# Group-major layout for the DRAM table of per-step pair data, with its staging buffer, stores and loads

A Trainium2 kernel in raw Bass, reviewed for correctness before it was run.

## The reference

~~~python
import numpy as np
import jax
import jax.numpy as jnp
def _softmax(x, axis=-1):
    return jax.nn.softmax(x, axis=axis)
def _gelu(x):
    return jax.nn.gelu(x, approximate=True)
def _silu(x):
    return jax.nn.silu(x)
def _sigmoid(x):
    return jax.nn.sigmoid(x)
def _layernorm(x, axis=-1, eps=1e-05):
    m = jnp.mean(x, axis=axis, keepdims=True)
    v = jnp.var(x, axis=axis, keepdims=True)
    return (x - m) / jnp.sqrt(v + eps)
def _scatter_add(tgt, idx, src, axis=0):
    return tgt.at[idx].add(src)
def _segment_sum(src, seg, n):
    return jax.ops.segment_sum(src, seg, n)
kernel_name = 'mk_gnn_resnorm_d4_gnn_r8_6271f7'
def setup_inputs(seed: int=0):
    np.random.seed(seed)
    _w = jnp.asarray
    def _rec_inputs():
        import jax
        import jax.numpy as jnp
        _gk = jax.random.key(seed)
        x = -0.0005121 + 1.001 * jax.random.normal(jax.random.fold_in(_gk, 1), (6250, 64), jnp.float32)
        src = jax.random.randint(jax.random.fold_in(_gk, 2), (200000,), 0, 6250, jnp.int32)
        dst = jax.random.randint(jax.random.fold_in(_gk, 3), (200000,), 0, 6250, jnp.int32)
        _o = jnp.argsort(dst, stable=True)
        src = src[_o]
        dst = dst[_o]
        edge_attr_16 = 0.000254156 + 0.999948 * jax.random.normal(jax.random.fold_in(_gk, 12), (200000, 16), jnp.float32)
        edge_attr_32 = 0.000216709 + 1.00012 * jax.random.normal(jax.random.fold_in(_gk, 13), (200000, 32), jnp.float32)
        edge_weight = jax.random.uniform(jax.random.fold_in(_gk, 15), (200000,), jnp.float32, 0.0, 1)
        return (x, src, dst, edge_attr_16, edge_attr_32, edge_weight)
    x, src, dst, edge_attr_16, edge_attr_32, edge_weight = _rec_inputs()
    def _L0_gnn_setup():
        import jax, jax.numpy as jnp
        import numpy as np
        N, E, F, FE, L = (6250, 100000, 64, 16, 2)
        AVG_DEG_LOG = float(np.log(17.0))
        EPS_STD = 1e-05
        EPS_BN = 1e-05
        def _pna_layer(x, src, dst, edge_attr, We, be, Wp, bp, Wo, bo, Wl, bl, g, b):
            n = x.shape[0]
            e = edge_attr @ We.T + be
            m = jnp.concatenate([x[dst], x[src], e], axis=-1) @ Wp.T + bp
            ones = jnp.ones((m.shape[0],), x.dtype)
            cnt = jax.ops.segment_sum(ones, dst, n)
            ssum = jax.ops.segment_sum(m, dst, n)
            denom = jnp.maximum(cnt, 1.0)[:, None]
            mean = ssum / denom
            mean_sq = jax.ops.segment_sum(m * m, dst, n) / denom
            std = jnp.sqrt(jnp.maximum(mean_sq - mean * mean, 0.0) + EPS_STD)
            mn = jax.ops.segment_min(m, dst, n)
            mn = jnp.where(jnp.isfinite(mn), mn, 0.0)
            mx = jax.ops.segment_max(m, dst, n)
            mx = jnp.where(jnp.isfinite(mx), mx, 0.0)
            agg = jnp.concatenate([mean, mn, mx, std, ssum], axis=-1)
            deg = jnp.maximum(cnt, 1.0)[:, None]
            amp = jnp.log(deg + 1.0) / AVG_DEG_LOG
            att = AVG_DEG_LOG / jnp.log(deg + 1.0)
            out = jnp.concatenate([agg, agg * amp, agg * att], axis=-1)
            out = jnp.concatenate([x, out], axis=-1) @ Wo.T + bo
            out = out @ Wl.T + bl
            mu = out.mean(axis=0)
            var = out.var(axis=0)
            out = (out - mu) / jnp.sqrt(var + EPS_BN) * g + b
            return jax.nn.relu(out)
        key = jax.random.key(seed)
        ks = jax.random.split(key, 13)
        s = 0.05
        return {'x': jax.random.normal(ks[0], (N, F), jnp.float32), 'edge_index': jax.random.randint(ks[1], (2, E), 0, N, dtype=jnp.int32), 'edge_attr': jax.random.normal(ks[2], (E, FE), jnp.float32), 'W_edge': s * jax.random.normal(ks[3], (L, F, FE), jnp.float32), 'b_edge': s * jax.random.normal(ks[4], (L, F), jnp.float32), 'W_pre': s * jax.random.normal(ks[5], (L, F, 3 * F), jnp.float32), 'b_pre': s * jax.random.normal(ks[6], (L, F), jnp.float32), 'W_post': s * jax.random.normal(ks[7], (L, F, 16 * F), jnp.float32), 'b_post': s * jax.random.normal(ks[8], (L, F), jnp.float32), 'W_lin': s * jax.random.normal(ks[9], (L, F, F), jnp.float32), 'b_lin': s * jax.random.normal(ks[10], (L, F), jnp.float32), 'bn_gamma': jnp.ones((L, F), jnp.float32), 'bn_beta': jnp.zeros((L, F), jnp.float32)}
    _L0_gnn_all = _L0_gnn_setup()
    _L0_gnn_in = {k: v for k, v in _L0_gnn_all.items() if k in ('W_edge', 'b_edge', 'W_pre', 'b_pre', 'W_post', 'b_post', 'W_lin', 'b_lin', 'bn_gamma', 'bn_beta')}
    del _L0_gnn_all
    def _L1_gnn_setup():
        import jax, jax.numpy as jnp
        import numpy as np
        N_NODES = 12500
        N_EDGES = 200000
        D_FEAT = 64
        key = jax.random.key(seed)
        k_seq, k_val, k_src, k_dst = jax.random.split(key, 4)
        seq = jax.random.normal(k_seq, (N_NODES, D_FEAT), dtype=jnp.float32)
        edge_val = jax.random.uniform(k_val, (N_EDGES,), dtype=jnp.float32)
        edge_src = jax.random.randint(k_src, (N_EDGES,), 0, N_NODES, dtype=jnp.int32)
        edge_dst = jax.random.randint(k_dst, (N_EDGES,), 0, N_NODES, dtype=jnp.int32)
        return {'seq': seq, 'edge_val': edge_val, 'edge_src': edge_src, 'edge_dst': edge_dst, 'propa_times': 3}
    _L1_gnn_all = _L1_gnn_setup()
    _L1_gnn_in = {k: v for k, v in _L1_gnn_all.items() if k in ()}
    del _L1_gnn_all
    def _L2_gnn_setup():
        import jax, jax.numpy as jnp
        import numpy as np
        N_NODES = 12500
        N_EDGES = 200000
        DIM = 64
        LAYERS = 2
        key = jax.random.key(seed)
        k1, k2, k3, k4 = jax.random.split(key, 4)
        h = jax.random.normal(k1, (N_NODES, DIM), dtype=jnp.float32)
        w = jax.random.uniform(k2, (N_EDGES,), dtype=jnp.float32)
        src = jax.random.randint(k3, (N_EDGES,), 0, N_NODES, dtype=jnp.int32)
        dst = jax.random.randint(k4, (N_EDGES,), 0, N_NODES, dtype=jnp.int32)
        return {'h': h, 'w': w, 'src': src, 'dst': dst}
    _L2_gnn_all = _L2_gnn_setup()
    _L2_gnn_in = {k: v for k, v in _L2_gnn_all.items() if k in ()}
    del _L2_gnn_all
    def _L3_gnn_setup():
        import jax, jax.numpy as jnp
        import numpy as np
        N_NODES = 6250
        N_EDGES = 100000
        D_NODE = 64
        D_EDGE = 32
        D_HID = 128
        def _mlp(x, W1, b1, W2, b2):
            return jax.nn.relu(x @ W1 + b1) @ W2 + b2
        key = jax.random.key(seed)
        ks = jax.random.split(key, 12)
        inp = {'nodes': jax.random.normal(ks[0], (N_NODES, D_NODE), dtype=jnp.float32), 'row': jax.random.randint(ks[1], (N_EDGES,), 0, N_NODES, dtype=jnp.int32), 'col': jax.random.randint(ks[2], (N_EDGES,), 0, N_NODES, dtype=jnp.int32), 'edge_features': jax.random.normal(ks[3], (N_EDGES, D_EDGE), dtype=jnp.float32)}
        d_in_msg = 2 * D_NODE + D_EDGE
        inp['mW1'] = jax.random.normal(ks[4], (d_in_msg, D_HID), dtype=jnp.float32) / np.sqrt(d_in_msg)
        inp['mb1'] = jnp.zeros((D_HID,), dtype=jnp.float32)
        inp['mW2'] = jax.random.normal(ks[5], (D_HID, D_NODE), dtype=jnp.float32) / np.sqrt(D_HID)
        inp['mb2'] = jnp.zeros((D_NODE,), dtype=jnp.float32)
        d_in_upd = 2 * D_NODE
        inp['uW1'] = jax.random.normal(ks[6], (d_in_upd, D_HID), dtype=jnp.float32) / np.sqrt(d_in_upd)
        inp['ub1'] = jnp.zeros((D_HID,), dtype=jnp.float32)
        inp['uW2'] = jax.random.normal(ks[7], (D_HID, D_NODE), dtype=jnp.float32) / np.sqrt(D_HID)
        inp['ub2'] = jnp.zeros((D_NODE,), dtype=jnp.float32)
        return inp
    _L3_gnn_all = _L3_gnn_setup()
    _L3_gnn_in = {k: v for k, v in _L3_gnn_all.items() if k in ('mW1', 'mb1', 'mW2', 'mb2', 'uW1', 'ub1', 'uW2', 'ub2')}
    del _L3_gnn_all
    return {'x': x, 'src': src, 'dst': dst, 'edge_attr_16': edge_attr_16, 'edge_attr_32': edge_attr_32, 'edge_weight': edge_weight, 'L0_gnn_W_edge': _L0_gnn_in['W_edge'], 'L0_gnn_b_edge': _L0_gnn_in['b_edge'], 'L0_gnn_W_pre': _L0_gnn_in['W_pre'], 'L0_gnn_b_pre': _L0_gnn_in['b_pre'], 'L0_gnn_W_post': _L0_gnn_in['W_post'], 'L0_gnn_b_post': _L0_gnn_in['b_post'], 'L0_gnn_W_lin': _L0_gnn_in['W_lin'], 'L0_gnn_b_lin': _L0_gnn_in['b_lin'], 'L0_gnn_bn_gamma': _L0_gnn_in['bn_gamma'], 'L0_gnn_bn_beta': _L0_gnn_in['bn_beta'], 'L3_gnn_mW1': _L3_gnn_in['mW1'], 'L3_gnn_mb1': _L3_gnn_in['mb1'], 'L3_gnn_mW2': _L3_gnn_in['mW2'], 'L3_gnn_mb2': _L3_gnn_in['mb2'], 'L3_gnn_uW1': _L3_gnn_in['uW1'], 'L3_gnn_ub1': _L3_gnn_in['ub1'], 'L3_gnn_uW2': _L3_gnn_in['uW2'], 'L3_gnn_ub2': _L3_gnn_in['ub2']}
def reference(x, src, dst, edge_attr_16, edge_attr_32, edge_weight, L0_gnn_W_edge, L0_gnn_b_edge, L0_gnn_W_pre, L0_gnn_b_pre, L0_gnn_W_post, L0_gnn_b_post, L0_gnn_W_lin, L0_gnn_b_lin, L0_gnn_bn_gamma, L0_gnn_bn_beta, L3_gnn_mW1, L3_gnn_mb1, L3_gnn_mW2, L3_gnn_mb2, L3_gnn_uW1, L3_gnn_ub1, L3_gnn_uW2, L3_gnn_ub2):
    import jax
    import jax.numpy as jnp
    def _L0_gnn_ref(x, edge_index, edge_attr, W_edge, b_edge, W_pre, b_pre, W_post, b_post, W_lin, b_lin, bn_gamma, bn_beta):
        import jax, jax.numpy as jnp
        import numpy as np
        N, E, F, FE, L = (6250, 100000, 64, 16, 2)
        AVG_DEG_LOG = float(np.log(17.0))
        EPS_STD = 1e-05
        EPS_BN = 1e-05
        def _pna_layer(x, src, dst, edge_attr, We, be, Wp, bp, Wo, bo, Wl, bl, g, b):
            n = x.shape[0]
            e = edge_attr @ We.T + be
            m = jnp.concatenate([x[dst], x[src], e], axis=-1) @ Wp.T + bp
            ones = jnp.ones((m.shape[0],), x.dtype)
            cnt = jax.ops.segment_sum(ones, dst, n)
            ssum = jax.ops.segment_sum(m, dst, n)
            denom = jnp.maximum(cnt, 1.0)[:, None]
            mean = ssum / denom
            mean_sq = jax.ops.segment_sum(m * m, dst, n) / denom
            std = jnp.sqrt(jnp.maximum(mean_sq - mean * mean, 0.0) + EPS_STD)
            mn = jax.ops.segment_min(m, dst, n)
            mn = jnp.where(jnp.isfinite(mn), mn, 0.0)
            mx = jax.ops.segment_max(m, dst, n)
            mx = jnp.where(jnp.isfinite(mx), mx, 0.0)
            agg = jnp.concatenate([mean, mn, mx, std, ssum], axis=-1)
            deg = jnp.maximum(cnt, 1.0)[:, None]
            amp = jnp.log(deg + 1.0) / AVG_DEG_LOG
            att = AVG_DEG_LOG / jnp.log(deg + 1.0)
            out = jnp.concatenate([agg, agg * amp, agg * att], axis=-1)
            out = jnp.concatenate([x, out], axis=-1) @ Wo.T + bo
            out = out @ Wl.T + bl
            mu = out.mean(axis=0)
            var = out.var(axis=0)
            out = (out - mu) / jnp.sqrt(var + EPS_BN) * g + b
            return jax.nn.relu(out)
        src, dst = (edge_index[0], edge_index[1])
        for l in range(L):
            x = _pna_layer(x, src, dst, edge_attr, W_edge[l], b_edge[l], W_pre[l], b_pre[l], W_post[l], b_post[l], W_lin[l], b_lin[l], bn_gamma[l], bn_beta[l])
        return x
    def _L1_gnn_ref(seq, edge_val, edge_src, edge_dst, propa_times):
        import jax, jax.numpy as jnp
        import numpy as np
        N_NODES = 12500
        N_EDGES = 200000
        D_FEAT = 64
        n = seq.shape[0]
        for _ in range(propa_times):
            msgs = edge_val[:, None] * seq[edge_src]
            seq = jax.ops.segment_sum(msgs, edge_dst, num_segments=n)
        return seq
    def _L2_gnn_ref(h, w, src, dst):
        import jax, jax.numpy as jnp
        import numpy as np
        N_NODES = 12500
        N_EDGES = 200000
        DIM = 64
        LAYERS = 2
        N = h.shape[0]
        deg = jnp.maximum(jax.ops.segment_sum(w, dst, num_segments=N), 1.0)
        norm = deg[:, None] ** (-0.5)
        embs = [h]
        for _ in range(LAYERS):
            h_norm = h * norm
            m = h_norm[src] * w[:, None]
            neigh_sum = jax.ops.segment_sum(m, dst, num_segments=N)
            h = neigh_sum * norm
            embs.append(h)
        return jnp.mean(jnp.stack(embs, axis=1), axis=1)
    def _L3_gnn_ref(nodes, row, col, edge_features, mW1, mb1, mW2, mb2, uW1, ub1, uW2, ub2):
        import jax, jax.numpy as jnp
        import numpy as np
        N_NODES = 6250
        N_EDGES = 100000
        D_NODE = 64
        D_EDGE = 32
        D_HID = 128
        def _mlp(x, W1, b1, W2, b2):
            return jax.nn.relu(x @ W1 + b1) @ W2 + b2
        msg_in = jnp.concatenate([nodes[row], nodes[col], edge_features], axis=-1)
        messages = _mlp(msg_in, mW1, mb1, mW2, mb2)
        aggregated = jax.ops.segment_sum(messages, col, num_segments=nodes.shape[0])
        upd_in = jnp.concatenate([nodes, aggregated], axis=-1)
        return _mlp(upd_in, uW1, ub1, uW2, ub2)
    edge_index = jnp.stack([src, dst])
    x = _layernorm(x + _L0_gnn_ref(x, edge_index, edge_attr_16, L0_gnn_W_edge, L0_gnn_b_edge, L0_gnn_W_pre, L0_gnn_b_pre, L0_gnn_W_post, L0_gnn_b_post, L0_gnn_W_lin, L0_gnn_b_lin, L0_gnn_bn_gamma, L0_gnn_bn_beta), axis=-1)
    x = _layernorm(x + _L1_gnn_ref(x, edge_weight, src, dst, 3), axis=-1)
    x = _layernorm(x + _L2_gnn_ref(x, edge_weight, src, dst), axis=-1)
    x = _layernorm(x + _L3_gnn_ref(x, src, dst, edge_attr_32, L3_gnn_mW1, L3_gnn_mb1, L3_gnn_mW2, L3_gnn_mb2, L3_gnn_uW1, L3_gnn_ub1, L3_gnn_uW2, L3_gnn_ub2), axis=-1)
    return x
_drawn_inputs = setup_inputs
def setup_inputs(seed=0):
    import zlib
    import numpy as np
    out = dict(_drawn_inputs(seed))
    spreads = {'L0_gnn_bn_gamma': (1.0, 0.2),
     'L0_gnn_bn_beta': (0.0, 0.1),
     'L3_gnn_mb1': (0.0, 0.1),
     'L3_gnn_mb2': (0.0, 0.1),
     'L3_gnn_ub1': (0.0, 0.8),
     'L3_gnn_ub2': (0.0, 0.784)}
    factors = {'edge_attr_16': 8.0,
     'L0_gnn_W_edge': 8.0,
     'L0_gnn_b_edge': 48.824,
     'L0_gnn_b_post': 200.0,
     'L0_gnn_b_lin': 200.0,
     'L0_gnn_b_pre': 33.197}
    for name, (base, spread) in spreads.items():
        noise = np.random.default_rng([zlib.crc32(name.encode()), seed]).standard_normal(out[name].shape)
        drawn = base * np.exp(spread * noise) if base else spread * noise
        out[name] = jnp.asarray(drawn.astype(out[name].dtype))
    for name, factor in factors.items():
        out[name] = (out[name] * factor).astype(out[name].dtype)
    return out
~~~

## The kernel before

This version passed the check below.

Parts that the change does not touch are left out, as marked.

~~~python
import numpy as np
import concourse.bass as bass
from concourse import mybir
from contextlib import ExitStack
N, E, F, FE16, FE32, HID = 6250, 200000, 64, 16, 32, 128
P = 128
NB = -(-N // P)
NP = NB * P
TG = 16
GE = TG * P
NI = -(-E // (2 * GE))
NG = 2 * NI
EP = NG * GE
NT = EP // P
SUB = 4
SE = GE // SUB
ST = TG // SUB
D4 = 4
NGR = NP // D4
GB = P // D4
AW = NB * D4
STEPS = 2 * NG * TG
SG = TG
SC = -(-STEPS // P)
SPARE = TG
BLK = GB * AW
BIG = 1.7e38
AVG = float(np.log(17.0))
EPS = 1e-5
CB = 7
NC4 = -(-NB // 4)
KINDS = ["pna", "pna", "mlp"]
NPASS = len(KINDS)
W_OF = {"pna": 4 * F, "mlp": HID}
assert NT + NGR <= STEPS + 1
def before(per_pass):
    out = [0]
    for kind in KINDS:
        out.append(out[-1] + per_pass[kind])
    return out
LOADS = {"pna": 5, "mlp": 3}
LD0 = before({k: 16 * NI * v for k, v in LOADS.items()})
SCANS = {"pna": 2, "mlp": 1}
SC0 = before({k: NG * SUB * v for k, v in SCANS.items()})
MIDS = {"pna": 4, "mlp": 1}
MD0 = before({k: NG * SUB * v for k, v in MIDS.items()})
ONE0 = before({k: NG * SUB for k in SCANS})
PR0 = before({"pna": NG * SG, "mlp": 0})
SG0 = before({"pna": NG, "mlp": NG})
ST0 = before({k: 16 * NI for k in SCANS})
ER0 = before({k: 16 * NB for k in SCANS})
GT0 = before({k: 16 * NI * ST for k in SCANS})
TC = -(-NT // P)
UR = 2 * NP + P
XT0 = {0: 0, 1: NC4, 2: 2 * NC4}
PJN = {0: NC4, 1: NC4, 2: -(-NB // 2)}
PJ0 = {0: 0, 1: NC4, 2: 2 * NC4}
SQRTS = [("log",)] + [(n, l, c) for l in (0, 1) for n, m in (("agg", NB // CB), ("bn", 1)) for c in range(m)] \
    + [("ln", 0), ("norm",), ("ln", 1), ("ln", 2), ("ln", 3)]
ORD = {s: n + 1 for n, s in enumerate(SQRTS)}
def build(nc, inp, out):
    f32, bf16, i32 = mybir.dt.float32, mybir.dt.bfloat16, mybir.dt.int32
    ALU, ACT, AX = mybir.AluOpType, mybir.ActivationFunctionType, mybir.AxisListType.X
    ctx = ExitStack()
    with ctx:
        def sb(name, shape, dt=f32):
            return ctx.enter_context(nc.sbuf_tensor(name, shape, dt))
        def sem(name):
            return ctx.enter_context(nc.semaphore(name))
        vtab = nc.dram_tensor("vtab", (NP, HID), f32).ap()
        utab = nc.dram_tensor("utab", (UR, HID), f32).ap()
        rank_d = nc.dram_tensor("rank_d", (NG, GE), bf16).ap()
        base_d = nc.dram_tensor("base_d", (TC * P,), i32).ap()
        keep_d = nc.dram_tensor("keep_d", (NG, GE), bf16).ap()
        ends_d = nc.dram_tensor("ends_d", (NGR,), i32).ap()
        step_d = nc.dram_tensor("step_d", (P, 3, SC * P), f32).ap()
        same_d = nc.dram_tensor("same_d", (SC * P + 1,), f32).ap()
        dest_d = nc.dram_tensor("dest_d", (SC * P,), i32).ap()
        group_d = nc.dram_tensor("group_d", ((NGR + SPARE) * P, AW), f32).ap()
        scan_d = {k: nc.dram_tensor(f"scan_{k}", (EP, w), f32).ap() for k, w in W_OF.items()}
        scan_store = {k: v.rearrange("(g p t) w -> g p (t w)", p=P, t=TG) for k, v in scan_d.items()}
        arena = sb("arena", [P, NB * 4 * F])
        ident = sb("ident", [P, P])
        lim_buf = sb("lim_buf", [P, 2 * SE])
        ones = sb("ones", [P, P])
        down = lim_buf[:, 0:P]
        corner = lim_buf[:, P:2 * P]
        sgn = sb("sgn", [P, 1])
        nid = sb("nid", [P, NB])
        valid = sb("valid", [P, NB])
        cnt = sb("cnt", [P, NB])
        nz = sb("nz", [P, NB])
        rden = sb("rden", [P, NB])
        amp = sb("amp", [P, NB])
        att = sb("att", [P, NB])
        norm = sb("norm", [P, NB])
        eidx = sb("eidx", [P, NB], i32)
        cur = sb("cur", [P, NB, F])
        acc = sb("acc", [P, NB, F])
        tmp = sb("tmp", [P, NB, F])
        adst = sb("adst", [P, NB, F])
        xt = sb("xt", [F, NP])
        st1 = sb("st1", [P, NB])
        st2 = sb("st2", [P, NB])
        idx = sb("idx", [P, 2, TG], i32)
        src_all = sb("src_all", [P, NT], i32)
        keep = sb("keep", [P, 2, GE], bf16)
        step_in = sb("step_in", [P, 2, 3, SG])
        same = sb("same", [P, 2, SG])
        attr = sb("attr", [FE32, 2, GE])
        gat = sb("gat", [P, 2 * GE])
        mid = sb("mid", [P, 4 * SE])
        dest = sb("dest", [1, 2, SG], i32)
        stage = sb("stage", [P, 2, 4, AW])
        iota_c = sb("iota_c", [P, AW])
        b2, ub2 = iota_c[:, 0:F], iota_c[:, F:2 * F]
        mu, sd = mid[:, 0:F], mid[:, F:2 * F]
        ints = lim_buf[:, 2 * P:1024].bitcast(i32)
# ... lines 119 to 139 left out
        ps = ctx.enter_context(nc.psum_tensor("ps", [P, 8, 512], f32))
# ... lines 141 to 162 left out
        ends = {k: arena[:, 0:NB * w].rearrange("p (b w) -> p b w", w=w) for k, w in W_OF.items()}
        agg = gat[:, 0:CB * 5 * F].rearrange("p (b c) -> p b c", c=5 * F)
        aggt = gat[:, CB * 5 * F:CB * 5 * F + 6 * P].rearrange("p (r k n) -> p r k n", r=2, k=3)
        vu = arena[:, 0:NB * 2 * HID].rearrange("p (b w) -> p b w", w=2 * HID)
        used = [0]
        def carve(rows, *free):
            n = int(np.prod(free))
            part = mid[0:rows, used[0]:used[0] + n]
            used[0] += n
            return part.rearrange("p (k n) -> p k n", k=free[0]) if len(free) > 1 else part
        dcur = arena[:, 0:NT].bitcast(i32)
        dprev = arena[:, NT:2 * NT].bitcast(i32)
        keep0 = keep[:, 0, 0:NT]
        lasti = arena[:, 2 * NT:3 * NT].bitcast(i32)
        lastf = arena[:, 3 * NT:4 * NT]
        lcmp = arena[:, 4 * NT:5 * NT]
        drow = arena[:, 0:NP].rearrange("p (b n) -> p b n", n=P).bitcast(i32)
        dcmp = arena[:, NP:2 * NP].rearrange("p (b n) -> p b n", n=P)
        tcount = st1
        tidx = carve(P, NB).bitcast(i32)
        pdst = arena[:, 0:SC * P].rearrange("p (c n) -> p c n", n=P)
        psrc = arena[:, SC * P:2 * SC * P].rearrange("p (c n) -> p c n", n=P)
        pw = arena[:, 2 * SC * P:3 * SC * P].rearrange("p (c n) -> p c n", n=P)
        in_group = tmp[:, 0:NB // 2 * 2, :].rearrange("p (b r) f -> p b (r f)", r=2)
        pblk = gat[:, 0:SC * P].rearrange("p (c n) -> p c n", n=P)
        slotf = arena[:, 0:NGR]
        scmp = arena[:, NGR:2 * NGR]
        slots = arena[:, 2 * NGR:3 * NGR].bitcast(i32)
        sid = carve(P, SC)
        gs = carve(P, SC)
        gs4 = carve(P, SC)
        tsf = carve(P, SC)
        ts = carve(P, SC).bitcast(i32)
        gsm = carve(P, SC)
        endt = carve(NB, GB)
        endi = carve(NB, GB).bitcast(i32)
        endg = carve(NB, GB)
        samet = carve(SC, P)
        samen = carve(SC, P)
        destf = carve(SC, P)
        desti = carve(SC, P).bitcast(i32)
        spare = carve(SC, P)
        turned_in = acc[:, 0:24, :].rearrange("p b f -> p (b f)").rearrange("p (r k n) -> p r k n", r=4, k=3)
        ccount = st2
        ub = carve(P, NB)
        eint = carve(P, NB).bitcast(i32)
        epart = carve(P, 3, NB).bitcast(i32)
        pet = [carve(F, F) for l in range(2)]
        wlt = [carve(F, F) for l in range(2)]
        we = [carve(F, FE16) for l in range(2)]
        be = [carve(F, 1) for l in range(2)]
        bo = [carve(F, 1) for l in range(2)]
        bp = [carve(1, F) for l in range(2)]
        bl = [carve(1, F) for l in range(2)]
        wo = [gat[0:F, 1024 * l:1024 * (l + 1)] for l in range(2)]
        ld_w = sem("weights_loaded")
        ld_d = sem("dst_loaded")
        made = sem("constants_made")
        keep_ok = sem("keep_made")
        keep_st = sem("keep_stored")
        t_ok = sem("tile_index_made")
        drow_ok = sem("dst_rows_gathered")
        ub_ok = sem("upper_bounds_made")
        ubp_ok = sem("bounds_shifted")
        wps = sem("weight_products")
        wcp = sem("weight_products_copied")
        ld = [sem(f"group_loaded{q}") for q in range(2)]
        gt = [[sem(f"gathered{q}_{s}") for s in range(SUB)] for q in range(2)]
        ends_ok = sem("group_ends_made")
        ends_st = sem("group_ends_stored")
        slot_ld = sem("group_ends_loaded")
        pair_ok = sem("pair_tiles_made")
        pair_ld = sem("pair_edges_gathered")
        pkey_ok = sem("pair_keys_made")
        pair_t = sem("pair_keys_turned")
        pair_s = sem("pair_keys_copied")
        pair_st = [sem(f"pair_keys_stored{r}") for r in range(4)]
        sh_ok = sem("pairs_shifted")
        same_in = sem("same_group_flags")
        same_t = sem("same_group_turned")
        same_ok = sem("same_group_made")
        same_st = sem("same_group_stored")
        hot = sem("one_hots_made")
        bld = sem("pair_products")
        acd = sem("pair_rows_added")
# ... lines 248 to 325 left out
        def blocks(eng, body):
            for b in range(3):
                body(b, b // 2, b % 2)
            with eng.Fori(1, (NB - 1) // 2) as i:
                body(2 * i + 1, i, 1)
                body(2 * i + 2, i + 1, 0)
        def bcast(ap, n):
            return ap.unsqueeze(2).broadcast_to([P, ap.shape[1], n])
        def chunks(n, size):
            return [(j, j * size, min(size, n - j * size)) for j in range(-(-n // size))]
        wl = []
        @block.sync
        def _(sp):
# ... lines 339 to 342 left out
                wl.append(1)
                sp.dma_start(dst, src).then_inc(ld_w, 16)
            for l in range(2):
                w(proj[l][:, 0:F], inp["wpT"][l, F:2 * F, :])
                w(proj[l][:, F:2 * F], inp["wpT"][l, 0:F, :])
                w(pet[l][:, :], inp["wpT"][l, 2 * F:3 * F, :])
                w(wlt[l][:, :], inp["wlT"][l, :, :])
                w(we[l][:, :], inp["we"][l, :, :])
                w(be[l][:, :], inp["be"][l:l + 1, :].rearrange("a f -> f a"))
                w(bo[l][:, :], inp["bo"][l:l + 1, :].rearrange("a f -> f a"))
                w(bp[l][:, :], inp["bp"][l:l + 1, :])
                w(bl[l][:, :], inp["bl"][l:l + 1, :])
                w(wo[l], inp["wo"][l, :, :])
                w(gam[l][:, :], inp["gam"][l, :].partition_broadcast(P))
                w(bet[l][:, :], inp["bet"][l, :].partition_broadcast(P))
            w(src_all[:, :], inp["src_t"])
            w(cur[:, :, :], inp["x"].rearrange("(b p) f -> p b f", p=P))
            w(p3[:, 0:HID], inp["mw1"][0:F, :])
            w(p3[:, HID:2 * HID], inp["mw1"][F:2 * F, :])
            w(p3b[:, HID:2 * HID], inp["mb1"].rearrange("(a f) -> a f", a=1))
            w(w1c[:, :], inp["mw1"][2 * F:2 * F + FE32, :])
            w(w2[:, :], inp["mw2"])
            w(u1a[:, :], inp["uw1"][0:F, :])
            w(u1b[:, :], inp["uw1"][F:2 * F, :])
            w(ub1[:, :], inp["ub1"].rearrange("(f a) -> f a", a=1))
            w(u2[:, :], inp["uw2"])
            sp.wait_ge(keep_ok, 1)
            sp.dma_start(keep_d.rearrange("g n -> (g n)").rearrange("(p n) -> p n", p=P), keep0).then_inc(keep_st, 16)
            sp.wait_ge(keep_st, 16)
            sp.wait_ge(ends_ok, 1)
            sp.dma_start(ends_d.rearrange("(b g) -> b g", b=NB), endi[:, :]).then_inc(ends_st, 16)
            sp.wait_ge(ends_st, 16)
            sp.dma_start(slots[:, :], ends_d.partition_broadcast(P)).then_inc(slot_ld, 16)
            sp.wait_ge(same_ok, 1)
            sp.dma_start(same_d[0:SC * P].rearrange("(c n) -> c n", c=SC), samet[:, :]).then_inc(same_st, 16)
            sp.dma_start(same_d[SC * P:SC * P + 1].rearrange("(c n) -> c n", c=1), samet[0:1, 0:1]).then_inc(same_st, 16)
            sp.wait_ge(same_st, 32)
            sp.dma_start(samen[:, :], same_d[1:SC * P + 1].rearrange("(c n) -> c n", c=SC)).then_inc(samen_ld, 16)
            sp.wait_ge(dest_ok, 1)
            sp.dma_start(dest_d.rearrange("(c n) -> c n", c=SC), desti[:, :]).then_inc(dest_st, 16)
            for c in range(SC):
                sp.wait_ge(pair_s, c + 1)
                sp.dma_start(step_d[:, :, c * P:(c + 1) * P], turned_in[:, c % 4, :, :]).then_inc(pair_st[c % 4], 16)
            for c in range(4):
                sp.wait_ge(pair_st[c], 16 * len(range(c, SC, 4)))
            sp.wait_ge(dest_st, 16)
            def store_pairs(k, g, s, q):
                n = SUB * g + s
                reach(sp, acd, PR0[k], 4 * (n + 1))
                sp.sem_inc(go_sp, 1)
                for m in range(4):
                    v = sp.value_load(dest[0:1, q, 4 * s + m:4 * s + m + 1], min_val=0, max_val=(NGR + SPARE - 1) * P)
                    sp.dma_start(group_d[bass.ds(v, P), :], stage[:, s % 2, m, :]).then_inc(ast[s % 2], 16)
            for k, kind in enumerate(KINDS):
                if k == 2:
                    sp.wait_ge(er, ER0[2])
                    for q in range(2):
                        sp.wait_ge(ast[q], 256 * NG)
                    sp.wait_ge(rk_go, 1)
                    flat = keep_d.rearrange("g n -> (g n)")
                    full = NT // P
                    sp.dma_start(tile_keep[:, 0:full, :], flat[0:full * P * P].rearrange(
                        "(c p n) -> p c n", p=P, n=P)).then_inc(rk_ld, 16)
                    sp.dma_start(tile_keep[0:NT % P, full, :], flat[full * P * P:EP].rearrange(
                        "(p n) -> p n", n=P)).then_inc(rk_ld, 16)
                    for j in range(5):
                        if j == 2:
                            sp.wait_ge(rk_ok, 1)
                            flat = rank_d.rearrange("g n -> (g n)")
                            sp.dma_start(flat[0:full * P * P].rearrange("(c p n) -> p c n", p=P, n=P),
                                         rank[:, 0:full, :]).then_inc(rk_st, 16)
                            sp.dma_start(flat[full * P * P:EP].rearrange("(p n) -> p n", n=P),
                                         rank[0:NT % P, full, :]).then_inc(rk_st, 16)
                            sp.dma_start(base_d.rearrange("(c p) -> p c", p=P), placei[:, 0:TC],
                                         allow_slow_non_contiguous=True).then_inc(rk_st, 16)
                            sp.dma_start(b2, inp["mb2"].partition_broadcast(P)).then_inc(b2_ld, 16)
                            sp.dma_start(ub2, inp["ub2"].partition_broadcast(P)).then_inc(b2_ld, 16)
                        def load_block(b, c, r):
                            reach(sp, lnp, 0, NB * j + b - 1)
                            sp.dma_start(ablk[:, (r + j) % 2, :, :].rearrange("p (g d) s -> p g (d s)", g=GB),
                                         group_d[0:NGR * P, :].rearrange("(n g p) w -> n p g w", g=GB, p=P)[
                                             b, :, :, :]).then_inc(ablk_ld[(r + j) % 2], 16)
                        blocks(sp, load_block)
                sp.wait_ge(tbr, k + 1)
                if kind == "mlp":
                    sp.dma_start(vtab.rearrange("(b p) f -> p b f", p=P), vu[:, :, 0:HID]).then_inc(tab, 16)
                    sp.dma_start(utab[0:NP, :].rearrange("(b p) f -> p b f", p=P),
                                 vu[:, :, HID:2 * HID]).then_inc(tab, 16)
                    sp.dma_start(utab[NP:NP + P, :], vu[:, 0, HID:2 * HID]).then_inc(tab, 16)
                    sp.wait_ge(rk_st, 48)
                    sp.dma_start(dest[:, 0, :], base_d[0:SG].rearrange("(a n) -> a n", a=1)).then_inc(bse[0], 16)
                    sp.wait_ge(spread, 16 * NB)
                else:
                    for h in range(2):
                        sp.dma_start(vtab[:, h * F:(h + 1) * F].rearrange("(b p) f -> p b f", p=P),
                                     tmp[:, :, :]).then_inc(tab, 16)
                def windows(i, q):
                    g = 2 * i + q
                    at = bass.ds((g + 1) * SG, SG)
                    sp.dma_start(dest[:, 1 - q, :], base_d[at].rearrange("(a n) -> a n", a=1)).then_inc(bse[1 - q], 16)
                    sp.wait_ge(bse[q], 16 * (i + 1))
                    sp.sem_inc(go_sp, 1)
                    for s in range(SUB):
                        if s == SUB - 1:
                            reach(sp, scn, SC0[k], (g - 1) * SUB)
                            sp.sem_inc(go_sp, 1)
                            sp.dma_start(keep[:, q, :], keep_d[g, :].partition_broadcast(P)).then_inc(ld[q], 16)
                            sp.dma_start(rank_in[:, q, :], rank_d[g, :].partition_broadcast(P)).then_inc(ld[q], 16)
                            sp.dma_start(attr[:, q, :], inp["a32_g"][g, :, :]).then_inc(ld[q], 16)
                        reach(sp, zt, ONE0[k], SUB * (g - 2) + s + 1)
                        sp.sem_inc(go_sp, 1)
                        for t in range(s * ST, (s + 1) * ST):
                            v = sp.value_load(dest[0:1, q, t:t + 1], min_val=0, max_val=NP)
                            sp.dma_start(ugat[:, q, t, :], utab[bass.ds(v, P), :]).then_inc(win[q][s], 16)
                def body(i):
                    for q in range(2):
                        if kind == "mlp":
                            windows(i, q)
                            continue
                        reach(sp, scn, SC0[k], (2 * i + q - 1) * SUB * SCANS[kind])
                        g = 2 * i + q
                        sp.dma_start(keep[:, q, :], keep_d[g, :].partition_broadcast(P)).then_inc(ld[q], 16)
                        if kind == "pna":
                            sp.dma_start(attr[0:FE16, q, :], inp["a16_g"][g, :, :]).then_inc(ld[q], 16)
                            at = bass.ds(PR0[k] + g * SG, SG)
                            sp.dma_start(step_in[:, q, :, :], step_d[:, :, at]).then_inc(ld[q], 16)
                            sp.dma_start(same[:, q, :], same_d[at].partition_broadcast(P)).then_inc(ld[q], 16)
                            sp.dma_start(dest[:, q, :], dest_d[at].rearrange("(a n) -> a n", a=1)).then_inc(ld[q], 16)
                            if not (isinstance(i, int) and i == 0 and q == 0):
                                for s in range(SUB):
                                    store_pairs(k, g - 1, s, 1 - q)
                turns(sp, body)
                if kind == "mlp":
                    sp.wait_ge(bse[0], 16 * (NI + 1))
                if kind == "pna":
                    for s in range(SUB):
                        store_pairs(k, NG - 1, s, 1)
                if k == 1:
                    sp.wait_ge(bns, 3)
                    sp.dma_start(adst[:, :, :], inp["x"].rearrange("(b p) f -> p b f", p=P)).then_inc(xin, 16)
            sp.wait_ge(fin, 1)
            full = N // P
            sp.dma_start(out[0:full * P, :].rearrange("(b p) f -> p b f", p=P), acc[:, 0:full, :]).then_inc(outs, 16)
            sp.dma_start(out[full * P:N, :], acc[0:N - full * P, full, :]).then_inc(outs, 16)
            sp.wait_ge(outs, 32)
        @block.gpsimd
        def _(pool):
            pool.memset(ident[:, :], 0.0).then_inc(made, 1)
            pool.memset(ones[:, :], 1.0).then_inc(made, 1)
            pool.memset(lim_buf[:, 0:2 * P], 0.0).then_inc(made, 1)
            pool.iota(inid, pattern=[[P, NB]], base=0, channel_multiplier=1).then_inc(made, 1)
            pool.iota(isid, pattern=[[P, SC]], base=0, channel_multiplier=1).then_inc(made, 1)
            pool.iota(icol, pattern=[[1, AW]], base=0, channel_multiplier=0).then_inc(made, 1)
            pool.iota(isp, pattern=[[0, P // SPARE], [1, SPARE]], base=NGR, channel_multiplier=0).then_inc(made, 1)
            pool.iota(igrp, pattern=[[1, GB]], base=0, channel_multiplier=GB).then_inc(made, 1)
            pool.wait_ge(made, 8)
            pool.affine_select(out=ident[:, :], in_=ident[:, :], compare_op=ALU.not_equal, fill=1.0,
                               base=0, pattern=[[-1, P]], channel_multiplier=1).then_inc(made, 1)
            pool.affine_select(out=down, in_=down, compare_op=ALU.not_equal, fill=1.0,
                               base=1, pattern=[[-1, P]], channel_multiplier=1).then_inc(made, 1)
            pool.affine_select(out=corner, in_=corner, compare_op=ALU.not_equal, fill=1.0,
                               base=1 - P, pattern=[[P, P]], channel_multiplier=1).then_inc(made, 1)
            pool.wait_ge(t_ok, 1)
            for b in range(NB):
                pool.indirect_dma_start(drow[:, b, :], None, inp["dst_tiles"],
                                        bass.IndirectOffsetOnAxis(ap=tidx[:, b:b + 1], axis=0)).then_inc(drow_ok, 16)
            pool.wait_ge(pair_ok, 1)
            for c in range(SC):
                for dst, src in ((pdst.bitcast(i32), "dst_tiles"), (psrc.bitcast(i32), "src_tiles"), (pw, "w_tiles")):
                    pool.indirect_dma_start(dst[:, c, :], None, inp[src], bass.IndirectOffsetOnAxis(
                        ap=ts[:, c:c + 1], axis=0)).then_inc(pair_ld, 16)
            need = 0
            for k, kind in enumerate(KINDS):
                need += 48 if kind == "mlp" else 32
                pool.wait_ge(tab, need)
                if kind == "mlp":
                    for b in range(NB):
                        pool.indirect_dma_start(utab, bass.IndirectOffsetOnAxis(
                            ap=placei[:, TC + b:TC + b + 1], axis=0), vu[:, b, HID:2 * HID], None).then_inc(spread, 16)
                def body(i):
                    for q in range(2):
# ... lines 524 to 526 left out
                        pool.sem_inc(go, 1)
                        pool.tensor_copy(idx[:, q, :], src_all[:, bass.ds(g * TG, TG)]).then_inc(staged, 1)
                        reach(pool, staged, SG0[k], g + 1)
                        for s in range(SUB):
                            reach(pool, zt, ONE0[k], SUB * (g - 2) + s + 1)
                            pool.sem_inc(go, 1)
                            for t in range(s * ST, (s + 1) * ST):
                                pool.indirect_dma_start(gat_m[:, q, t, :], None, vtab, bass.IndirectOffsetOnAxis(
                                    ap=idx[:, q, t:t + 1], axis=0)).then_inc(gt[q][s], 16)
                turns(pool, body)
                for q in range(2):
                    pool.wait_ge(st[q], ST0[k + 1])
                for b in range(NB):
                    pool.indirect_dma_start(ends[kind][:, b, :], None, scan_d[kind], bass.IndirectOffsetOnAxis(
                        ap=eidx[:, b:b + 1], axis=0)).then_inc(er, 16)
        @block.vector
        def _(dve):
# ... lines 544 to 671 left out
            def one_hots(q, s):
                cols = step_in[:, q, :, 4 * s:4 * s + 4]
                dve.tensor_tensor(hot_l[:, s % 2, :, :], iota_c[:, 0:P].unsqueeze(1).broadcast_to([P, 4, P]),
                                  bcast(cols[:, 1, :], P), ALU.is_equal).then_inc(hot, 1)
# ... lines 676 to 709 left out
            def segment_scans(k, kind):
                def body(i):
                    for q in range(2):
                        g = 2 * i + q
                        reach(dve, ld[q], LD0[k], 16 * LOADS[kind] * (i + 1))
                        for s in range(SUB):
                            n = SUB * g + s
# ... lines 717 to 729 left out
                            if kind == "pna":
# ... lines 731 to 734 left out
                                for m in range(4):
                                    reach(dve, acd, PR0[k], 4 * n + m)
                                    last_row = stage[:, s % 2, m - 1, :] if m else stage[:, 1 - s % 2, 3, :]
                                    dve.scalar_tensor_tensor(
# ... lines 739 to 854 left out
        def _(act):
            def root(name, ap, log=False):
                act.wait_ge(rq, ORD[name])
                act.activation(ap, ap, ACT.Ln if log else ACT.Sqrt).then_inc(rs, 1)
            def turned(k):
                for j, b, n in chunks(NB, 4):
                    act.wait_ge(xtp, XT0[k] + j + 1)
                    act.activation(xt[:, b * P:(b + n) * P], ps[0:F, j % 4, 0:n * P], ACT.Copy).then_inc(xts, 1)
            def evacuate(k, kind, g, s, q):
                w = W_OF[kind]
                n = SUB * g + s
                reach(act, bt, ONE0[k], n + 1)
                if s == 0:
                    reach(act, st[q], ST0[k], 8 * g - 8 * q)
                o = rows_out[kind][:, q, s * ST * w:(s + 1) * ST * w]
                if kind == "pna":
                    src = ps[:, 4 + 2 * (s % 2):6 + 2 * (s % 2), :].rearrange("p a n -> p (a n)")
                else:
                    src = ps[:, 4 + s, :]
                act.activation(o, src, ACT.Copy).then_inc(ev, 1)
                if s == SUB - 1:
                    reach(act, ev, ONE0[k], n + 1)
                    act.dma_start(scan_store[kind][g, :, :], rows_out[kind][:, q, 0:TG * w]).then_inc(st[q], 16)
            def rows(k, kind):
                def body(i):
                    for q in range(2):
                        g = 2 * i + q
                        for s in range(SUB):
                            n = SUB * g + s
                            if s == 0:
                                reach(act, ld[q], LD0[k], 16 * LOADS[kind] * (i + 1))
                            reach(act, zt, ONE0[k], n + 1)
                            reach(act, scn, SC0[k], SCANS[kind] * (n - 1))
                            if kind == "pna":
                                r = s % 2
                                act.activation(qm[0:F, r, 0, :], ps[0:F, r, :], ACT.Copy).then_inc(md, 1)
                                act.activation(qm[F:2 * F, r, 0, :], ps[F:2 * F, r, :], ACT.Square).then_inc(md, 1)
                                act.activation(qm[:, r, 1, :], ps[:, r, :], ACT.Copy, scale=sgn[:, 0:1]).then_inc(md, 1)
                                act.activation(lim[:, r, :], keep[:, q, s * SE:(s + 1) * SE], ACT.Copy,
                                               bias=-BIG, scale=2 * BIG).then_inc(md, 1)
                            if kind == "mlp":
                                act.activation(qm[:, s % 2, 0, :], ps[:, s % 2, :], ACT.Relu).then_inc(md, 1)
                            behind(i, q, s, 2, lambda *at: evacuate(k, kind, *at))
                turns(act, body)
                for s in (SUB - 2, SUB - 1):
                    evacuate(k, kind, NG - 1, s, 1)
            root(("log",), st2[:, :], log=True)
            for c in range(SC):
                act.wait_ge(pair_t, c + 1)
                reach(act, pair_st[c % 4], 0, 16 * (c // 4))
                act.activation(turned_in[:, c % 4, :, :], ps[:, c % 4, 0:3 * P].rearrange("p (k n) -> p k n", k=3),
                               ACT.Copy).then_inc(pair_s, 1)
            for l in range(2):
                turned(l)
                rows(l, "pna")
                for c in range(NB // CB):
                    root(("agg", l, c), agg[:, :, 3 * F:4 * F])
                    for b in range(c * CB, (c + 1) * CB):
                        act.wait_ge(atp, NB * l + b + 1)
                        reach(act, omp, NB * l, b - 1)
                        act.activation(aggt[:, b % 2, 0:2, :], ps[:, b % 2, 0:2 * P].rearrange("p (k n) -> p k n", k=2),
                                       ACT.Copy).then_inc(ats, 1)
                        act.activation(aggt[0:F, b % 2, 2, :], ps[0:F, b % 2, 2 * P:3 * P], ACT.Copy).then_inc(ats, 1)
                root(("bn", l, 0), sd[:, :])
            root(("ln", 0), st2[:, :])
            for j in range(5):
                to = acc if j in (0, 2) else tmp
                def block_rows(b, r):
                    reach(act, lbt, NB * j, b + 1)
                    if j == 0:
                        act.activation(norm[:, bass.ds(b, 1)], ps[:, 2 + r, F:F + 1], ACT.Copy)
                    act.activation(to[:, bass.ds(b, 1), :].rearrange("p a f -> p (a f)"), ps[:, 2 + r, 0:F],
                                   ACT.Copy).then_inc(lnc, 1)
                def block_out(b, c, r):
                    m = F + 1 if j == 0 else F
                    reach(act, lnp, NB * j, b + 1)
                    reach(act, lbt, NB * j, b - 1)
                    act.activation(outt[0:m, r, :], ps[0:m, r, 0:P], ACT.Copy).then_inc(ltc, 1)
                    if not (isinstance(b, int) and b == 0):
                        block_rows(b - 1, 1 - r)
                blocks(act, block_out)
                block_rows(NB - 1, (NB - 1) % 2)
                if j == 2:
                    root(("norm",), st2[:, :])
                    root(("ln", 1), st2[:, :])
            root(("ln", 2), st2[:, :])
            turned(2)
            rows(2, "mlp")
            for j, b, n in chunks(NB, 4):
                act.wait_ge(m_e, j + 1)
                act.activation(mid[:, 0:n * P], ps[:, 0, 0:n * P], ACT.Copy).then_inc(m_et, 1)
                act.wait_ge(m_t, j + 1)
                act.activation(mid[0:F, 512:512 + n * P], ps[0:F, 2, 0:n * P], ACT.Copy).then_inc(m_ts, 1)
                act.wait_ge(m_h, j + 1)
                act.activation(mid[:, 1024:1024 + n * P], ps[:, 3, 0:n * P], ACT.Relu, bias=ub1[:, 0:1]).then_inc(m_hs, 1)
            root(("ln", 3), st2[:, :])
        @block.tensor
        def _(pe):
# ... lines 953 to 981 left out
            for c in range(SC):
                reach(pe, pair_s, 0, c - 3)
                for n, v in enumerate((pdst, psrc, pw)):
                    last = pe.transpose(ps[:, c % 4, n * P:(n + 1) * P], v[:, c, :], ident[:, :])
                last.then_inc(pair_t, 1)
            pe.wait_ge(pair_s, SC)
            def project(k):
                for j, b, n in chunks(NB, 4):
# ... lines 990 to 1004 left out
            def pair_rows(k, g, s, q):
# ... lines 1006 to 1008 left out
                reach(pe, hot, 5 * ONE0[k], 5 * (n + 1))
                reach(pe, acd, PR0[k], 4 * n)
                for m in range(4):
                    last = mm(ps[:, 2 + m // 2, (m % 2) * AW:(m % 2 + 1) * AW], hot_l[:, s % 2, m, :],
# ... lines 1013 to 1028 left out
            def edges(k, kind):
                def body(i):
                    for q in range(2):
                        g = 2 * i + q
                        for s in range(SUB):
                            reach(pe, gt[q][s], GT0[k], 16 * ST * (i + 1))
                            if kind == "mlp":
                                pe.wait_ge(win[q][s], 16 * ST * (i + 1))
                        reach(pe, ld[q], LD0[k], 16 * LOADS[kind] * (i + 1))
                        for s in range(SUB):
                            n = SUB * g + s
# ... lines 1040 to 1054 left out
                            last.then_inc(zt, 1)
                            behind(i, q, s, 1, lambda *at: pair_rows(k, *at))
                            behind(i, q, s, 2, lambda *at: turn_back(k, kind, *at))
                turns(pe, body)
                pair_rows(k, NG - 1, SUB - 1, 1)
# ... lines 1060 to 1150 left out
def kernel(**inputs):
# ... lines 1152 to 1181 left out
    inp = {n: nc.dram_tensor(f"in_{n}", v.shape, mybir.dt.from_np(v.dtype), kind="ExternalInput").ap()
           for n, v in arrays.items()}
    out = nc.dram_tensor("out_0", (N, F), mybir.dt.float32, kind="ExternalOutput").ap()
# ... lines 1185 to 1188 left out
~~~

## The change

The table `step_d` holds three rows (destination, source, weight) of per-edge data for every pair step, and the PNA passes load sixteen steps of it per edge group. The change stores the table as blocks of one group each, with the three rows of a group side by side. A group's load then reads one contiguous run of 48 floats per partition instead of three runs of 16. The Scalar engine does the reordering when it copies the transposed data out of PSUM into `turned_in`, so the store to DRAM is also one contiguous run per partition.

~~~diff
--- before.py
+++ after.py
@@ -72,9 +72,9 @@
         rank_d = nc.dram_tensor("rank_d", (NG, GE), bf16).ap()
         base_d = nc.dram_tensor("base_d", (TC * P,), i32).ap()
         keep_d = nc.dram_tensor("keep_d", (NG, GE), bf16).ap()
         ends_d = nc.dram_tensor("ends_d", (NGR,), i32).ap()
-        step_d = nc.dram_tensor("step_d", (P, 3, SC * P), f32).ap()
+        step_d = nc.dram_tensor("step_d", (P, SC * P // SG, 3, SG), f32).ap()
         same_d = nc.dram_tensor("same_d", (SC * P + 1,), f32).ap()
         dest_d = nc.dram_tensor("dest_d", (SC * P,), i32).ap()
         group_d = nc.dram_tensor("group_d", ((NGR + SPARE) * P, AW), f32).ap()
         scan_d = {k: nc.dram_tensor(f"scan_{k}", (EP, w), f32).ap() for k, w in W_OF.items()}
@@ -201,9 +201,10 @@
         samen = carve(SC, P)
         destf = carve(SC, P)
         desti = carve(SC, P).bitcast(i32)
         spare = carve(SC, P)
-        turned_in = acc[:, 0:24, :].rearrange("p b f -> p (b f)").rearrange("p (r k n) -> p r k n", r=4, k=3)
+        turned_in = acc[:, 0:24, :].rearrange("p b f -> p (b f)").rearrange(
+            "p (r g k n) -> p r g k n", r=4, k=3, n=SG)
         ccount = st2
         ub = carve(P, NB)
         eint = carve(P, NB).bitcast(i32)
         epart = carve(P, 3, NB).bitcast(i32)
@@ -381,9 +382,9 @@
             sp.wait_ge(dest_ok, 1)
             sp.dma_start(dest_d.rearrange("(c n) -> c n", c=SC), desti[:, :]).then_inc(dest_st, 16)
             for c in range(SC):
                 sp.wait_ge(pair_s, c + 1)
-                sp.dma_start(step_d[:, :, c * P:(c + 1) * P], turned_in[:, c % 4, :, :]).then_inc(pair_st[c % 4], 16)
+                sp.dma_start(step_d[:, c * (P // SG):(c + 1) * (P // SG), :, :], turned_in[:, c % 4, :, :, :]).then_inc(pair_st[c % 4], 16)
             for c in range(4):
                 sp.wait_ge(pair_st[c], 16 * len(range(c, SC, 4)))
             sp.wait_ge(dest_st, 16)
             def store_pairs(k, g, s, q):
@@ -464,9 +465,10 @@
                         sp.dma_start(keep[:, q, :], keep_d[g, :].partition_broadcast(P)).then_inc(ld[q], 16)
                         if kind == "pna":
                             sp.dma_start(attr[0:FE16, q, :], inp["a16_g"][g, :, :]).then_inc(ld[q], 16)
                             at = bass.ds(PR0[k] + g * SG, SG)
-                            sp.dma_start(step_in[:, q, :, :], step_d[:, :, at]).then_inc(ld[q], 16)
+                            sp.dma_start(step_in[:, q, :, :], step_d[:, bass.ds(PR0[k] // SG + g, 1), :, :].rearrange(
+                                "p a k n -> p (a k) n")).then_inc(ld[q], 16)
                             sp.dma_start(same[:, q, :], same_d[at].partition_broadcast(P)).then_inc(ld[q], 16)
                             sp.dma_start(dest[:, q, :], dest_d[at].rearrange("(a n) -> a n", a=1)).then_inc(ld[q], 16)
                             if not (isinstance(i, int) and i == 0 and q == 0):
                                 for s in range(SUB):
@@ -901,10 +903,10 @@
             root(("log",), st2[:, :], log=True)
             for c in range(SC):
                 act.wait_ge(pair_t, c + 1)
                 reach(act, pair_st[c % 4], 0, 16 * (c // 4))
-                act.activation(turned_in[:, c % 4, :, :], ps[:, c % 4, 0:3 * P].rearrange("p (k n) -> p k n", k=3),
-                               ACT.Copy).then_inc(pair_s, 1)
+                act.activation(turned_in[:, c % 4, :, :, :].rearrange("p g k n -> p k g n"), ps[:, c % 4, 0:3 * P].rearrange(
+                    "p (k g n) -> p k g n", k=3, n=SG), ACT.Copy).then_inc(pair_s, 1)
             for l in range(2):
                 turned(l)
                 rows(l, "pna")
                 for c in range(NB // CB):
~~~

## The check

The check is the build for the chip, then a run in the instruction-level simulator with its race detector on. The run must end, and the outputs must be finite and agree with the reference within bounds. The ways it can end:

A. it passes
B. a data race: two accesses to the same memory (SBUF, PSUM or DRAM) that nothing orders, a PSUM bank conflict among them
C. a semaphore race: a wait that different increments can meet, or an increment or clear that is not ordered with a wait and can change what the wait sees
D. deadlock or hang: instructions wait on each other for ever, whether the build finds the cycle, the simulator stops, or the run times out
E. NaN or inf turns up in an output or on the way
F. wrong values: finite, but they differ from the reference by more than the check allows
G. a read of memory that was never written or still holds another tile's data, or an access out of bounds
H. the build refuses the kernel: no space, an operand or instruction that the hardware rules do not allow, or a check of the builder such as low-precision accumulation
I. the chip stops the program with an error

## The review, before the run

Constants: NB = 49, NG = 98, SG = 16, STEPS = 3136, SC = 25, P // SG = 8, PR0 = [0, 1568, 3136, 3136].

**Shapes.** `step_d` goes from (128, 3, 3200) to (128, 200, 3, 16), the same 9600 floats per partition. `turned_in` views 24 · 64 = 1536 floats as r=4, k=3, n=16, so g = 1536 / 192 = 8. Slot r still covers floats 384r to 384r + 383, the same bytes as before. Whatever protected that part of `acc` therefore still does.

**Index mapping.** After the transposes, PSUM column 128k + j of bank c % 4 holds row kind k of step 128c + j. The input view `"p (k g n) -> p k g n"` splits j into 16g + n. The output view of `turned_in` is permuted to the same (k, g, n) order, so element (k, g, n) lands at 48g + 16k + n in the slot.

The store puts this at block 8c + g, which is step (128c + 16g) / 16. The load takes block `PR0[k] // SG + g`. Pass 1 starts at step 1568 = 98 · 16, so the division is exact, and the block is the one that the old `at` named. `same_d` and `dest_d` keep `at` and so remain step-aligned with it.

**Bounds and first writes.** The last load is block 98 + 97 = 195 of 200. The 25 stores fill all 200 blocks, so no load touches unwritten DRAM.

**Operands.** The activation output has a partition dimension and three free dimensions with steps 16, 48 and 1. The input's free dimensions are 3, 8 and 16 over a contiguous run of 384. Both shapes are [128, 3, 8, 16]. The SBUF page of the Trainium skill describes an operand as a partition count plus a 4-D element layout, so three free dimensions should fit. All data is fp32, and the 384 columns stay inside one bank.

The store has four dimensions on each side. On both sides the last three are contiguous and collapse to 384 elements, so a dimension limit in the DMA builder should not matter.

On the load, `"p a k n -> p (a k) n"` merges a size-1 dimension of step 48 with k of step 16. The result [128, 3, 16] matches `step_in[:, q, :, :]`. Rearranging after a dynamic slice is already done in `to[:, bass.ds(b, 1), :].rearrange(...)`.

**Ordering, `turned_in`.** ACT writes slot c % 4 after `reach(act, pair_st[c % 4], 0, 16 * (c // 4))`. SP stores it after `sp.wait_ge(pair_s, c + 1)`. Each slot has its own semaphore with one store in flight, as before.

**Ordering, PSUM.** PE waits with `reach(pe, pair_s, 0, c - 3)` before reusing a bank, and ACT waits on `pair_t`. Both are unchanged.

**Ordering, `step_d`.** SP waits for all four `pair_st` totals (112, 96, 96, 96) before any group load. Later accesses only read it.

**Counts.** The load is still one DMA adding 16 to `ld[q]`. A PNA group therefore still has five loads, matching `LOADS["pna"] = 5`. `pair_s` still rises by one per chunk.

**Reuse of `step_in`.** Its slots are rewritten after the same `reach(sp, scn, ...)` as before, and the consumer slice `step_in[:, q, :, 4 * s:4 * s + 4]` sees the same layout.

**Registers and dynamic offset.** The block offset is now a multiple of 192 bytes. Dynamic offsets that are not powers of two already exist on SP in the `group_d` block load.

**Numerics.** An fp32 Copy moves the same values, and no arithmetic changes.

The least trusted place is the permuted activation output with three non-mergeable free dimensions, together with the four-dimensional store. A builder limit there would refuse the kernel. By the operand rules it fits, and the store collapses. A further reader of `turned_in` or `step_d` in omitted lines would also need changing, but the shown producer and consumer pairs are complete.

Chances: A 93%, B 1%, C 0.5%, D 0.5%, E 0.5%, F 1%, G 0.5%, H 2.5%, I 0.5%.

Forecast: A

## The result

The version passed the check.

## Which parts matter

Each of these was run through the same check:

- the change without its part at lines 385 to 385 (from `sp.dma_start(step_d[:, :, c * P:(c + 1) * P], turned_in[:, c % 4, :, :`) of the kernel before: was refused by the build ("IndexError: slice (Some(0), Some(128), None) for dimension 2 is out of range [0, 3] for [128, 200, 3, 16] /   line 1187, in kernel: build(nc, inp, out) /   line 338, in build: @block.sync")
- the change without its part at lines 468 to 468 (from `sp.dma_start(step_in[:, q, :, :], step_d[:, :, at]).then_inc(ld[q], 16`) of the kernel before: was refused by the build ("IndexError: For AP AP { tensor: Py(0x7f6fc807bf60), offset: Int(0), ap: BoxedI64Pairs([[9600, 128], [48, 200], [16, 3], [1, 16]]), const_val: None, runtime_checks: RuntimeChecks(None), dep_tracking_offset: None }, index DynSlice(start=0, size=16, step=1), with start_max=0, for dimension 2 is out of range [0, 3). This range may be overly conservative - you can refine it with nc.s_assert_within/ge/le() /   line 338, in build: @block.sync /   line 475, in _: turns(sp, body)")
- the change without its part at lines 905 to 906 (from `act.activation(turned_in[:, c % 4, :, :], ps[:, c % 4, 0:3 * P].rearra`) of the kernel before: gave wrong values ("output 0 (6250, 64): relative error 7.816e-01 (under 2e-2 is asked for); farthest at (3772, 2): -2.3965635299682617 for 1.5410529375076294")

## Why

The change moves one set of numbers into a new order, so five places have to agree on that order: the declarations of `step_d` and `turned_in`, the Scalar engine's copy, the SP store and the SP load. The semaphores and the bytes occupied stay the same.

**The copy.** PSUM column 128k + j holds row k of step 128c + j. The source is viewed as `"p (k g n) -> p k g n"` and the destination as `"p g k n -> p k g n"`, so both walk [128, 3, 8, 16] in one order. Element (k, g, n) lands at float 48g + 16k + n of its slot.

Of the three parts left out in the runs, this is the one that the build did not refuse. With the old copy put back, the build accepted [128, 8, 3, 16] as output against [128, 3, 128] as input, and the output came out with relative error 7.816e-01. By the reading, the old copy writes row k of step 128c + j at float 128k + j of the slot. For block 0 the load then reads row 0 correctly from floats 0 to 15. It takes row 1 from floats 16 to 31, where row 0 of steps 16 to 31 now lies.

**The store.** `step_d[:, c * (P // SG):(c + 1) * (P // SG), :, :]` covers blocks 8c to 8c + 7. The 25 stores fill all 200 blocks. With the old store put back, the build stops: the slice 0 to 128 is out of range on dimension 2 of [128, 200, 3, 16].

**The load.** `bass.ds(PR0[k] // SG + g, 1)` relies on SG dividing PR0[k]. PR0 is 0 and 1568 for the two PNA passes, and 1568 / 16 = 98 exactly. The last load is block 98 + 97 = 195, inside 200. With the old load put back, the build stops with an IndexError on the same dimension of size 3. A wrong block base that stays in range would read written data of other steps. By the reading that gives wrong values (not run).

**Step alignment with the other tables.** `same` and `dest` are still loaded through `at`, which begins at step PR0[k] + 16g. Block PR0[k] / 16 + g begins at that same step.

**Ordering of `turned_in`.** Its slot r still covers 384 floats, because 8 · 3 · 16 = 3 · 128. ACT reuses a slot after `reach(act, pair_st[c % 4], 0, 16 * (c // 4))`, which counts every earlier store from that slot. SP stores after `sp.wait_ge(pair_s, c + 1)`. Dropping the first wait would leave the store's read and the next copy's write unordered (not run).

**Ordering of `step_d`.** SP waits on `pair_st[c], 16 * len(range(c, SC, 4))`, that is 112, 96, 96 and 96, before any group load. Each of the four semaphores counts only its own slot's stores.

**Counts.** The load is still one DMA on `ld[q]`, so `LOADS["pna"] = 5` still describes a PNA group.

The evidence does not settle whether the new layout is faster, since no timing is shown. The new declarations of `step_d` and `turned_in` were not left out on their own. The consumers of `step_in` stand partly in lines left out, and the pass covers them as they are.

## On a chip

The simulator pass says nothing of the speed of the new transfers, and no run on a chip is shown. The ordering that such a run would need rests on the code: SP waits for the full count on each slot's own `pair_st` before it reads `step_d` back. The DMA page of the Trainium skill says the full increment means the data has landed, and asks for one semaphore per slot in flight.

## The review in hindsight

The forecast of A was right. The deciding step was the index mapping: "element (k, g, n) lands at 48g + 16k + n in the slot", followed to the store's block 8c + g and the load's block `PR0[k] // SG + g`, with 1568 = 98 · 16 checked for the second pass. The waits and counts were then shown to be unchanged.

The place named as least trusted held. The review wrote "A builder limit there would refuse the kernel" of the permuted activation output and the four-dimensional store, judged that both fit, and the build took both. The run with the old copy shows another risk at the copy: the builder accepted two shapes with equal element counts and different orders, and the values were wrong. That risk was a silent one, which the review's own index mapping had already closed. The builder was strict at the store and the load, where a stale slice was refused.

## What to carry to other kernels

When a buffer's layout changes, follow a general element by its index formula through every writer, store, load and reader (a single fixed element can land right in a wrong order, as row 0 of block 0 does with the old copy), because an engine copy between views of equal size can build with the wrong order and give finite wrong values. Stale slices on a reshaped tensor may be refused by the bounds check, as two were here, but that check does not see order. When an offset in elements becomes an offset in blocks, check that every base divides exactly and that sibling tables still start at the same step.
